# A change to a kernel

A Trainium2 kernel in Tile. Each change is traced through the code before it is run; then its result is given, and at the end why.

## The inputs

The reference program's inputs, by name, type and shape:

~~~text
x: float32 [3125, 256]
src: int32 [53125]
dst: int32 [53125]
edge_attr_3: float32 [53125, 3]
edge_type_8: int32 [53125]
L0_gnn_Wl1: float32 [256, 256]
L0_gnn_Wr1: float32 [256, 256]
L0_gnn_att1: float32 [4, 64]
L0_gnn_b1: float32 [256]
L0_gnn_Wl2: float32 [256, 256]
L0_gnn_Wr2: float32 [256, 256]
L0_gnn_att2: float32 [1, 256]
L0_gnn_b2: float32 [256]
L0_ffn_W_fx: float32 [256, 512]
L0_ffn_b_fx: float32 [512]
L0_ffn_W_x: float32 [256, 512]
L0_ffn_b_x: float32 [512]
L0_ffn_W_slice: float32 [64, 64]
L0_ffn_b_slice: float32 [64]
L0_ffn_W_q: float32 [64, 64]
L0_ffn_W_k: float32 [64, 64]
L0_ffn_W_v: float32 [64, 64]
L0_ffn_W_out: float32 [512, 256]
L0_ffn_b_out: float32 [256]
L0_ffn_temperature: float32 [1, 8, 1, 1]
L1_gnn_weight: float32 [8, 256, 256]
L1_gnn_h_bias: float32 [256]
L1_gnn_loop_weight: float32 [256, 256]
L1_ffn_W_gat: float32 [256, 16]
L1_ffn_att_src: float32 [4, 4]
L1_ffn_att_dst: float32 [4, 4]
L1_ffn_b_gat: float32 [16]
L1_ffn_ln_gamma: float32 [16]
L1_ffn_ln_beta: float32 [16]
L1_ffn_W1: float32 [4, 256, 512]
L1_ffn_b1: float32 [4, 512]
L1_ffn_W2: float32 [4, 512, 256]
L1_ffn_b2: float32 [4, 256]
L1_ffn_edge_index: int32 [2, 65536]
L2_gnn_W1: float32 [256, 256]
L2_gnn_b1: float32 [256]
L2_gnn_W2: float32 [256, 256]
L2_gnn_b2: float32 [256]
L2_ffn_router_w: float32 [32, 256]
L2_ffn_router_b: float32 [32]
L2_ffn_W1: float32 [32, 256, 64]
L2_ffn_b1: float32 [32, 64]
L2_ffn_W2: float32 [32, 64, 256]
L2_ffn_b2: float32 [32, 256]
L3_gnn_W: float32 [256, 256]
L3_gnn_a_src: float32 [8, 32]
L3_gnn_a_dst: float32 [8, 32]
L3_gnn_edge_W: float32 [256, 3]
L3_gnn_edge_b: float32 [256]
L3_gnn_bias: float32 [256]
L3_ffn_Wg: float32 [256, 8]
L3_ffn_bg: float32 [8]
L3_ffn_W1: float32 [8, 256, 1024]
L3_ffn_b1: float32 [8, 1024]
L3_ffn_W2: float32 [8, 1024, 256]
L3_ffn_b2: float32 [8, 256]
~~~

## The kernel

This version passes the check below. Parts that the changes do not touch are left out, as marked.

~~~python
import itertools
import math
from contextlib import ExitStack
from types import SimpleNamespace
import concourse.bass as bass
import concourse.tile as tile
from concourse import mybir
from concourse._compat import with_exitstack
from concourse.masks import make_identity
F32 = mybir.dt.float32
BF16 = mybir.dt.bfloat16
I32 = mybir.dt.int32
AF = mybir.ActivationFunctionType
ALU = mybir.AluOpType
AX = mybir.AxisListType
PSUM = bass.MemoryType.PSUM
DRAM = bass.MemoryType.DRAM
P = 128
D = 256
KD = D // P
N = 3125
NT = (N + P - 1) // P
NP = NT * P
# ... lines 24 to 33 left out
def parts(tc, a, k, X, XNT):
    nc = tc.nc
    dram, ident, ident_b, lane, ones = k.dram, k.ident, k.ident_b, k.lane, k.ones
    def row(ap, n, pool, name):
        t = pool.tile([P, n], F32, name=name)
        nc.sync.dma_start(t, bass.AP(tensor=ap.tensor, offset=ap.offset, ap=[[0, P], [1, n]]))
        return t
# ... lines 41 to 52 left out
    def root_from(s, v, r, least):
        nc.vector.tensor_scalar_max(s, s, least)
        nc.vector.reciprocal(r, s)
        nc.vector.tensor_mul(r, r, v)
        nc.vector.tensor_add(s, s, r)
        nc.vector.tensor_scalar(s, s, 0.5, least, op0=ALU.mult, op1=ALU.max)
        nc.vector.reciprocal(r, s)
# ... lines 60 to 70 left out
        with tc.tile_pool(name="ln", bufs=1) as lp:
            xn = into if into is not None else lp.tile([P, NT, D], F32, name="xn")
# ... lines 73 to 95 left out
        rec = keep.tile([parts, J, words], F32, name=name + "_rec0")
        rec_i = rec.bitcast(I32)
        s_i = sp.tile([parts, J], I32, name="s_i")
        d_i = sp.tile([parts, J], I32, name="d_i")
# ... lines 100 to 106 left out
        nc.vector.tensor_single_scalar(t_i, d_i, 7, op=ALU.logical_shift_right)
        w_f = sp.tile([parts, J], F32, name="w_f")
        nc.vector.tensor_copy(w_f, t_i)
        past = sp.tile([parts, J], F32, name="past")
        nc.vector.tensor_scalar(past, d_i, float(N), None, op0=ALU.is_ge)
        nc.vector.scalar_tensor_tensor(w_f, past, 1000.0, w_f, op0=ALU.mult, op1=ALU.add)
# ... lines 113 to 121 left out
        before = sp.tile([P, P], F32, name="before")
# ... lines 123 to 140 left out
        nc.vector.tensor_scalar(pos, w_f, float(NT), DROPPED, op0=ALU.is_ge, op1=ALU.mult)
# ... lines 142 to 151 left out
        nc.gpsimd.iota(tile_no, pattern=[[1, TW]], base=0, channel_multiplier=0,
                       allow_small_or_imprecise_dtypes=True)
# ... lines 154 to 186 left out
        src, dst = a["L1_ffn_edge_index"][0], a["L1_ffn_edge_index"][1]
# ... lines 188 to 196 left out
        rec, pos_i, win = (keep.tile(list(d.shape), d.dtype, name=f"route_{n}")
                           for n, d in zip(("rec0", "pos", "win"), k.route))
# ... lines 199 to 211 left out
    def gather(pool, table, width, idx, name="g"):
        g = pool.tile([P, width], F32, name=name)
        gather.last = nc.gpsimd.indirect_dma_start(out=g, out_offset=None, in_=table,
                                                  in_offset=bass.IndirectOffsetOnAxis(ap=idx, axis=0))
        return g
    def one_hot(pool, rec, t):
        oh = pool.tile([P, P], F32, name="oh")
# ... lines 219 to 297 left out
    def sum_edges(T, rec, win, table, idx_word, acc, width, count=False):
# ... lines 299 to 315 left out
        oh = pool.tile([P, s.shape[1], E], F32, name=name)
        at = pool.tile([P, s.shape[1]], F32, name=name + "_at")
        nc.vector.tensor_tensor(oh, s, spread(best, [P, s.shape[1], E]), ALU.not_equal)
        nc.vector.scalar_tensor_tensor(oh, oh, 1000.0, iota_e, op0=ALU.mult, op1=ALU.add)
# ... lines 320 to 324 left out
        nc.gpsimd.iota(iota_e, pattern=[[0, NT], [1, E]], base=0, channel_multiplier=0,
                       allow_small_or_imprecise_dtypes=True)
        return iota_e
    def top2_gates(pool, s, E, iota_e=None):
# ... lines 329 to 349 left out
        st = pool.tile([E, NP], F32, name=name)
# ... lines 351 to 395 left out
            wlr = gp.tile([P, KD, 2 * D], F32, name="wlr")
# ... lines 397 to 458 left out
        PR = H // 2
# ... lines 460 to 528 left out
            at = sc.tile([P, PR, C], F32, name="at")
# ... lines 530 to 593 left out
        R = 8
# ... lines 595 to 627 left out
    def gat_gates(gc, O, hg, tmp, rows, iota_e=None):
        H, C = 4, 4
        HC, n = H * C, O.shape[1]
        S = [P, n, HC]
# ... lines 632 to 735 left out
        E, H = 32, 64
        PR = E // 2
# ... lines 738 to 783 left out
    def layer_gat_attr(rec, win, T):
# ... lines 785 to 788 left out
        with tc.tile_pool(name="ac", bufs=1) as ac:
# ... lines 790 to 798 left out
            M = ac.tile([P, NT, H], F32, name="M")
# ... lines 800 to 820 left out
                    att = pool.tile([4, P], F32, name="att")
# ... lines 822 to 843 left out
    def layer_moe():
        E = 8
        with tc.tile_pool(name="fc", bufs=1) as fc:
# ... lines 847 to 849 left out
            with tc.tile_pool(name="fps", bufs=2, space=PSUM) as fps:
# ... lines 851 to 857 left out
def general(tc, a, out, k):
    nc = tc.nc
    with tc.tile_pool(name="gconst", bufs=1) as const:
        X = const.tile([P, NT, D], F32, name="X")
# ... lines 862 to 876 left out
        deg = const.tile([P, NT], F32, name="deg")
        rec, win, T = f.sort_edges("edges", const, a["src"], a["dst"], 125, main_extra)
# ... lines 879 to 892 left out
E = 53125
EP = 125
EJ = E // EP
RW = 6
C4 = 4
def profile():
# ... lines 899 to 903 left out
    for g in range(NT):
        d = 1
        while True:
            tail = max(1.0 - sum(p[:d]), 0.0)
            c = N * tail
# ... lines 909 to 913 left out
KS = profile()
OFF = [sum(KS[:g]) for g in range(NT)]
TOT = sum(KS)
DC = KS[0] + 3
GD = 20
BATCH = 5
RJ = 512
RQ = N // 25
R1W = 568
R1S = R1W + 16
RC = 16
RSUB = 144
R2W = 520
KR = [n - 1 for n in KS]
OFFR = [sum(KR[:g]) for g in range(NT)]
TOTR = sum(KR)
# ... lines 930 to 936 stand in the diff
    return nc.gpsimd.indirect_dma_start(out=out_, out_offset=None, in_=table, in_offset=index(idx))
def scatter(tc, group, table, idx, in_, **bounds):
    s = tc.nc.gpsimd.indirect_dma_start(out=table, out_offset=index(idx), in_=in_, in_offset=None, **bounds)
    tc.declare_no_dep(s.ins, group=group, reason="each node has a row of its own")
    tc.add_to_no_dep_group(group, s.ins)
def pipeline(tc, seq, bufs, lead, fetch, steps, tail, beside=None, pace=2):
    at = SimpleNamespace(fetched=0, step=0, live=0, tails=[])
    n = len(seq)
    def turn():
        for _ in range(2):
# ... lines 947 to 951 left out
        if at.step < at.fetched or at.fetched == n:
            for j, step in enumerate(steps):
# ... lines 954 to 961 left out
        for t in list(at.tails):
            done = next(t, None)
# ... lines 964 to 972 left out
    ET = mybir.EngineType
    with tc.manual_schedule(engines={ET.PE, ET.Activation, ET.DVE}):
        with tc.manual_schedule(engines={ET.Pool, ET.SP}):
# ... lines 976 to 979 left out
def with_scores(nc, pool, w, att_r, H, name):
    C = D // H
    t = pool.tile([P, KD, D], F32, name=name)
    for k in range(KD):
        v = w[:, k, :].rearrange("p (h c) -> p h c", h=H)
        tv = t[:, k, :].rearrange("p (h c) -> p h c", h=H)
        nc.vector.tensor_mul(tv, v[:, :, :C], att_r.rearrange("p (h c) -> p h c", h=H))
        nc.vector.tensor_reduce(v[:, :, C:], tv, AX.X, ALU.add)
        nc.vector.tensor_scalar(v[:, :, C:], v[:, :, C:], 0.6, None, op0=ALU.mult)
def norm_stats(nc, f, pool, xs, name):
    n = len(xs)
    st = pool.tile([P, n, 6], F32, name=name + "_st")
    mv = pool.tile([P, n, 2], F32, name=name + "_mv")
    for i, x in enumerate(xs):
        nc.vector.bn_stats(st[:, i, :], x)
        nc.vector.bn_aggr(mv[:, i, :], st[:, i, :])
    var = pool.tile([P, n], F32, name=name + "_var")
    nc.vector.tensor_scalar_add(var, mv[:, :, 1], 1e-5)
    return mv, f.root(pool, var, [P, n], 1e-12, name)
# ... lines 999 to 1005 left out
def by_degree(tc, k, pool, psum, name, cls, total, slots, record, table, bad, ranks=None, into=None):
    nc = tc.nc
    R, M = cls.shape[0], cls.shape[1]
    cls_f = pool.tile([P, DC], F32, name="cls_f")
    nc.gpsimd.iota(cls_f, pattern=[[1, DC]], base=0, channel_multiplier=0, allow_small_or_imprecise_dtypes=True)
    before = pool.tile([P, P], F32, name="before")
# ... lines 1012 to 1016 left out
    S = [R, DC, M]
    oh = pool.tile(S, F32, name="oh0")
# ... lines 1019 to 1063 left out
        for _ in range(4):
            yield 0
def turned_round(nc, k, pool, psum, rank_i, record, into, first):
    R, M = rank_i.shape[0], rank_i.shape[1]
# ... lines 1068 to 1095 left out
    ps = psum(5 * NT)
# ... lines 1097 to 1109 left out
        at = pool.tile([P, 1], F32, name="tr_p")
        nc.gpsimd.iota(at, pattern=[[0, 1]], base=g * P, channel_multiplier=1, allow_small_or_imprecise_dtypes=True)
        nc.vector.scalar_tensor_tensor(at, at, float(first), at, op0=ALU.is_ge, op1=ALU.mult)
        nc.vector.tensor_tensor(into_i[:, g, 0:1], into_i[:, g, 0:1], at, ALU.add)
    yield 0
def route_keys(tc, a, k, pool, bad):
    nc = tc.nc
    k.keys_d = k.dram.tile([P, RJ + P], I32, name="keys_d")
    k.route_n = k.dram.tile([P, 1], F32, name="route_n")
    key = pool.tile([P, RJ + P], I32, name="rk")
    s_i = pool.tile([P, RJ], I32, name="rk_s")
    d_i = pool.tile([P, RJ], I32, name="rk_d")
    u = pool.tile([P, RJ], I32, name="rk_u")
    for t, i in ((s_i, 0), (d_i, 1)):
        nc.sync.dma_start(t, a["L1_ffn_edge_index"][i].rearrange("(p j) -> p j", j=RJ))
    nc.gpsimd.iota(u, pattern=[[0, RJ // P], [1, P]], base=0, channel_multiplier=0)
    nc.gpsimd.iota(key[:, RJ : RJ + RQ + 1], pattern=[[-25, RQ + 1]], base=3400, channel_multiplier=0)
    nc.vector.memset(key[:, RJ + RQ + 1 :], 0)
    here = pool.tile([P, RJ], F32, name="rk_h")
    nc.vector.tensor_scalar(here, d_i, float(N), None, op0=ALU.is_lt)
    n = pool.tile([P, 1], F32, name="rk_n")
    nc.vector.tensor_reduce(n, here, AX.X, ALU.add)
    nc.sync.dma_start(k.route_n, n)
    nc.vector.tensor_scalar(bad, n, float(R1W - RQ - 1), None, op0=ALU.is_gt)
    nc.vector.tensor_scalar(d_i, d_i, 3200.0, -1.0, op0=ALU.min, op1=ALU.mult)
    nc.vector.tensor_scalar(key[:, :RJ], d_i, 3400.0, None, op0=ALU.add)
    nc.vector.tensor_single_scalar(key, key, 19, op=ALU.logical_shift_left)
    nc.vector.tensor_scalar_min(s_i, s_i, N - 1)
    nc.vector.tensor_single_scalar(s_i, s_i, 7, op=ALU.logical_shift_left)
    nc.vector.tensor_tensor(s_i, s_i, u, ALU.bitwise_or)
    nc.vector.tensor_tensor(key[:, :RJ], key[:, :RJ], s_i, ALU.bitwise_or)
    nc.vector.memset(u, 2 ** 19 - 1)
    nc.vector.tensor_tensor(key[:, RJ : RJ + RQ + 1], key[:, RJ : RJ + RQ + 1], u[:, : RQ + 1], ALU.bitwise_or)
    nc.sync.dma_start(k.keys_d, key)
# ... lines 1144 to 1149 left out
            nc.vector.match_replace(out=keys, in_to_replace=top, in_values=keys, imm_value=-1.0)
            yield 0
def marks(nc, sorted_, marks_, n, at):
    for c in list(range(0, n - 8, 8)) + [n - 8]:
        nc.vector.max_index(out=at[:, c : c + 8], in_max=marks_[:, c : c + 8], in_values=sorted_)
        yield 0
def prologue(tc, a, k):
# ... lines 1157 to 1163 stand in the diff
            tc.tile_pool(name="prp", bufs=1, space=PSUM) as prp, \
            tc.tile_pool(name="prq", bufs=2, space=PSUM) as prq:
        d_i = pr.tile([EP, EJ], I32, name="d_i")
        nc.sync.dma_start(d_i, a["dst"].rearrange("(p j) -> p j", j=EJ))
        nx = pr.tile([EP - 1, 1], I32, name="nx")
# ... lines 1169 to 1251 stand in the diff
        nc.vector.memset(ends[:, EJ - 1 :], 1.0)
        nc.vector.tensor_tensor(ends[:, : EJ - 1], d_i[:, 1:], d_i[:, :-1], ALU.is_gt)
        nc.vector.tensor_tensor(ends[: EP - 1, EJ - 1 :], nx, d_i[: EP - 1, EJ - 1 :], ALU.is_gt)
        nc.vector.tensor_tensor(ends, ends, own, ALU.is_gt)
# ... lines 1256 to 1294 stand in the diff
    q = ctx.enter_context(tc.tile_pool(name="q", bufs=1))
# ... lines 1296 to 1312 stand in the diff
    live = q.tile([P, TOT], F32, name="live")
    slot = q.tile([P, KS[0]], F32, name="slot")
    nc.gpsimd.iota(slot, pattern=[[1, KS[0]]], base=0, channel_multiplier=0,
                   allow_small_or_imprecise_dtypes=True)
    zeros = q.tile([P, W1], F32, name="zeros")
    nc.vector.memset(zeros, 0.0)
    zero = zeros[0:1, :D]
    def pid(g):
        return PRi[:, g, 0:1]
    def table_of(name, width, rows=NP + 1):
        t = dram.tile([rows, width], F32, name=name)
        nc.sync.dma_start(t[NP : NP + 1, :], zero[:, :width])
        return t
    def batches():
        return [range(b, b + BATCH) for b in range(0, NT, BATCH)]
    def to_columns(pool, psum, x, into, plus=0.0):
        ps = psum.tile([P, KD, P], F32, name="tps", bufs=2)
        for c in range(KD):
            nc.tensor.transpose(ps[:, c, :], x[:, c * P : (c + 1) * P], ident)
        nc.scalar.activation(into, ps, AF.Copy, bias=plus)
    def norm_pieces(pool, psum, gs, into=None, then=()):
        n = len(gs)
        st = pool.tile([P, n, 6], F32, name="ln_st")
        mv = pool.tile([P, n, 2], F32, name="ln_mv")
        var, s_, r = (pool.tile([P, n], F32, name="ln_" + k_) for k_ in ("var", "s", "r"))
        for i, g in enumerate(gs):
            nc.vector.bn_stats(st[:, i, :], X[:, g, :])
# ... lines 1340 to 1345 left out
        xns, pss = {}, {}
        def scaled(g):
            i = g - gs[0]
            xns[g] = into[:, g, :] if into is not None else pool.tile([P, D], F32, name="xn")
            nc.vector.tensor_scalar(xns[g], X[:, g, :], mv[:, i, 0:1], r[:, i : i + 1],
                                    op0=ALU.subtract, op1=ALU.mult)
# ... lines 1352 to 1360 left out
        for _ in norm_pieces(pool, psum, gs, into):
# ... lines 1362 to 1373 left out
    def expert_places(pool, psum, ohs, n_exp, rows, T, pos_i, real=None):
        M = NT * len(ohs)
        S = [P, n_exp, M]
        oh = pool.tile(S, F32, name="pl_oh")
# ... lines 1378 to 1385 left out
        before = pool.tile([P, P], F32, name="pl_before")
# ... lines 1387 to 1399 left out
        n_f = pool.tile([P, n_exp], F32, name="pl_nf")
# ... lines 1401 to 1403 left out
        base = pool.tile([P, n_exp], F32, name="pl_base")
# ... lines 1405 to 1417 left out
        TW = -(-T // WG) * WG
        tile_no = pool.tile([1, TW], F32, name="pl_no")
        nc.gpsimd.iota(tile_no, pattern=[[1, TW]], base=0, channel_multiplier=0,
                       allow_small_or_imprecise_dtypes=True)
        past = pool.tile([1, TW, n_exp], F32, name="pl_past")
# ... lines 1423 to 1437 left out
        nc.gpsimd.iota(lane_p, pattern=[[0, 1]], base=0, channel_multiplier=1, allow_small_or_imprecise_dtypes=True)
        ps = psum.tile([P, 3 * n], F32, name="sb_ps", bufs=1)
# ... lines 1440 to 1479 left out
    def weigh(pool, psum, g, L, H, tiles, own=0, exps=None, bias=None):
        K = KS[g]
# ... lines 1482 to 1489 left out
        E = L
        if H == 4:
            E = exps(g, K * H).rearrange("p (k h) -> p k h", h=H)
# ... lines 1493 to 1504 left out
        held = []
# ... lines 1506 to 1511 left out
        todo = list(zip(chunks(g), tiles))
# ... lines 1513 to 1536 left out
    def gat(H, table, own_rows, att, fixed, expo, gp, mp, sp, psum, opened, finish, beside=None, ranked=0,
            bias=None):
        W = D + H
        C = D // H
        st = {}
        att_row = fixed[:, :W]
        nc.vector.memset(att_row, 1.0)
        nc.scalar.copy(att_row.rearrange("p (h c) -> p h c", h=H)[:, :, :C], att.rearrange("p (h c) -> p h c", h=H))
# ... lines 1545 to 1547 left out
        if H == 1:
            exps = expo[:, :P]
            nc.scalar.copy(exps, ident)
        def fetch(g, c, n, last):
            if c == 0:
                for a_ in range(g, min(g + 2, NT)):
                    if a_ not in st:
                        st[a_] = SimpleNamespace(R=own_rows(a_), tiles={})
            t = st[g].tiles[c] = gp.tile([P, C4, W + ranked], F32, name="gt")
            for s in range(n - last):
                gather(nc, t[:, s, :], table, recs_i[:, OFF[g] + c + s, 0:1])
        def own(g, c, n, last):
            if c == 0:
# ... lines 1561 to 1567 stand in the diff
                                 st[g].R[1][:, None, :].to_broadcast([P, n, W]))
            v = m[:, :n, :].rearrange("p s w -> p (s w)").rearrange("p (h c) -> p h c", h=n * H)[:, :, :C]
            nc.scalar.activation(v, v, AF.Abs)
            ms[g, c] = m
        def score(g, c, n, last):
            m, L = ms.pop((g, c)), st[g].L[:, c : c + n, :]
            nc.vector.tensor_mul(m[:, :n, :], m[:, :n, :], att_row[:, None, :].to_broadcast([P, n, W]))
# ... lines 1575 to 1579 left out
            if ranked:
                nc.scalar.copy(recs_i[:, OFF[g] + c : OFF[g] + c + n, 0], st[g].tiles[c][:, :n, W])
        ms = {}
        def tail(g):
            if H == 1:
                yield 0
            yield from weigh(sp, psum, g, st[g].L, H, list(st[g].tiles.values()), 1, exps, bias)
            st.pop(g)
            yield from finish(g, *weighed.pop(g))
        pipeline(tc, all_chunks(), gbufs, 8, fetch, (own, add, score), tail, beside)
    def plain_sum(table, idx, gp, psum, start, tail, beside=None):
        accs, tiles = {}, {}
        def fetch(g, c, n, last):
            t = tiles[g, c] = gp.tile([P, C4, D], F32, name="gt")
# ... lines 1594 to 1606 left out
    TILES, at = [], 0
# ... lines 1608 to 1614 left out
    TB = -(-at // P)
# ... lines 1616 to 1619 left out
    with tc.tile_pool(name="ep", bufs=1) as pool:
        NJ = max(n for _, n, _ in TILES)
        firsts = pool.tile([P, GD, NJ], F32, name="ep_first")
        for g, (w, _, _) in enumerate(TILES):
            nc.gpsimd.iota(firsts[:, g, :], pattern=[[w, NJ]], base=w, channel_multiplier=0,
                           allow_small_or_imprecise_dtypes=True)
        j_f = pool.tile([P, 1], F32, name="ep_j")
        nc.gpsimd.iota(j_f, pattern=[[0, 1]], base=0, channel_multiplier=1, allow_small_or_imprecise_dtypes=True)
        past = pool.tile([P, GD, NJ], F32, name="ep_past")
        nc.vector.tensor_scalar(past, firsts, j_f, None, op0=ALU.is_le)
# ... lines 1630 to 1641 left out
        for g, (w, _, _) in enumerate(TILES):
# ... lines 1643 to 1649 left out
    def edge_columns(wp, pool):
        W = pool.tile([P, TB, 2, P], F32, name="em_w")
        nc.vector.memset(W, 512.0)
        for g, (w, n, at) in enumerate(TILES):
            e = w * KS[g]
            full, rest = P // w, P % w * KS[g]
            rows = slots_of(g).rearrange("(s m) -> s m", s=2)
# ... lines 1657 to 1663 left out
        nc.gpsimd.iota(columns, pattern=[[1, 256]], base=0, channel_multiplier=0,
                       allow_small_or_imprecise_dtypes=True)
# ... lines 1666 to 1674 left out
        w, n, at = TILES[g]
# ... lines 1676 to 1684 left out
        w, n, _ = TILES[g]
# ... lines 1686 to 1719 left out
        at = keys[:, :P].bitcast(mybir.dt.uint32)
# ... lines 1721 to 1723 left out
        n_f = keys[:, 2 * P : 3 * P]
        nc.vector.tensor_sub(n_f[:, :RQ], at_f[:, 1 : RQ + 1], at_f[:, :RQ])
        nc.vector.tensor_scalar_add(n_f[:, :RQ], n_f[:, :RQ], -1.0)
        base = keys[:, 3 * P : 3 * P + 1]
        nc.gpsimd.iota(base, pattern=[[0, 1]], base=1, channel_multiplier=R1S, allow_small_or_imprecise_dtypes=True)
        nc.vector.tensor_scalar(at_f[:, :RQ], at_f[:, :RQ], base, None, op0=ALU.add)
        yield 0
        ps = psum.tile([P, W1], F32, name="lr", bufs=2)[:RQ, : 2 * P]
# ... lines 1732 to 1744 left out
    def route_merge(pool, psum, pieces, G):
        Gi = G.bitcast(I32)
        S = [RQ, P, RC]
        n = pool.tile([RQ, P], F32, name="rm_n")
        nc.vector.tensor_copy(n, pieces[:, 1, :])
        bad = pool.tile([P, 5], F32, name="rm_bad")
# ... lines 1751 to 1767 left out
        ps = psum(2)
        nc.tensor.matmul(ps, ones, count, start=True, stop=True)
# ... lines 1770 to 1774 left out
        nc.gpsimd.iota(local, pattern=[[0, 1]], base=2 - 3400 + 24, channel_multiplier=25,
                       allow_small_or_imprecise_dtypes=True)
        t_i = pool.tile(S, I32, name="rm_t")
        u = pool.tile(S, I32, name="rm_u")
        nc.gpsimd.iota(u, pattern=[[RC, P], [1, RC]], base=0, channel_multiplier=0)
# ... lines 1780 to 1815 left out
        at = pool.tile([RQ, 32], mybir.dt.uint32, name="rm_at")
# ... lines 1817 to 1819 left out
        deg = pool.tile([RQ, 25], F32, name="rm_deg")
        nc.vector.tensor_sub(deg, at_f[:, 1:], at_f[:, :25])
        nc.vector.tensor_scalar_add(deg, deg, -1.0)
        base = pool.tile([P, 1], F32, name="rm_base")
        nc.gpsimd.iota(base, pattern=[[0, 1]], base=1, channel_multiplier=R2W, allow_small_or_imprecise_dtypes=True)
        nc.vector.tensor_scalar(at_f, at_f, base[:RQ, :], None, op0=ALU.add)
        ids = pool.tile([P, 25], F32, name="rm_ids")
        nc.gpsimd.iota(ids, pattern=[[1, 25]], base=0, channel_multiplier=25, allow_small_or_imprecise_dtypes=True)
# ... lines 1828 to 1833 left out
        cls = pool.tile([RQ, 25], F32, name="rm_cls")
        nc.vector.tensor_scalar(cls, deg, 1.0, float(DC - 1), op0=ALU.add, op1=ALU.min)
        nc.vector.tensor_scalar_max(cls, cls, 0.0)
        yield from by_degree(tc, k, pool, psum, "perm2", cls, N, KR, (ids[:RQ, :], at_f[:, :25], deg), None,
                             bad[:, 2:3], None, (PR2, N))
        ps = psum(5)
        nc.tensor.matmul(ps, ones, bad, start=True, stop=True)
# ... lines 1841 to 1845 left out
    T2 = dram.tile([NP, W1], F32, name="T2")
    R2 = dram.tile([NT, P, 2 * W1], F32, name="R2")
    gbufs = 14
    with tc.tile_pool(name="gg", bufs=gbufs) as gp, tc.tile_pool(name="gm", bufs=3) as mp, \
            tc.tile_pool(name="gs", bufs=3) as sp, tc.tile_pool(name="gw", bufs=1) as wp, \
# ... lines 1851 to 1853 left out
        att1 = f.row(a["L0_gnn_att1"], D, wp, "att1")
        att2 = f.row(a["L0_gnn_att2"], D, wp, "att2")
        b1 = f.row(a["L0_gnn_b1"], D, wp, "b1")
        b2 = f.row(a["L0_gnn_b2"], D, wp, "b2")
        wlr = wp.tile([P, 2, KD, W1], F32, name="wlr2")
        for s, n in enumerate(("Wl2", "Wr2")):
            nc.sync.dma_start(wlr[:, s, :, :D], a["L0_gnn_" + n].rearrange("(k p) n -> p k n", p=P))
            with_scores(nc, wp, wlr[:, s], att2, 1, "ws")
        for r in (att1, att2):
# ... lines 1863 to 1875 stand in the diff
        def finish1(g, acc, den):
            e = sp.tile([P, D], F32, name="e", bufs=2)
            nc.scalar.activation(e, acc, AF.Relu, scale=-1.0)
            nc.scalar.activation(e, e, AF.Exp, scale=-1.0)
            yield 0
            h = sp.tile([P, D], F32, name="h")
            nc.vector.scalar_tensor_tensor(h, acc, 0.0, e, op0=ALU.max, op1=ALU.add)
# ... lines 1883 to 1886 left out
            for s in range(2):
                ps = psum.tile([P, W1], F32, name="lr", bufs=2)
                for c in range(KD):
                    nc.tensor.matmul(ps, ht[:, c, :], wlr[:, s, c, :], start=(c == 0), stop=(c == KD - 1))
# ... lines 1891 to 1894 left out
        gat(4, k.T1, own_rows1, att1, fixed, expo, gp, mp, sp, psum, opened1, finish1, ranked=1,
            bias=b1)
        nc.vector.tensor_scalar(live, pen, 1.0 / BIG, 1.0, op0=ALU.mult, op1=ALU.add)
        z = wp.tile([P, KD, D], F32, name="ws").rearrange("p k d -> p (k d)")[:, :TOT]
        nc.vector.scalar_tensor_tensor(z, recs_i[:, :, 0], 8.0, recs_i[:, :, 1], op0=ALU.mult, op1=ALU.add)
        nc.vector.tensor_scalar(z, z, float(-8 * NP), None, op0=ALU.add)
        nc.vector.tensor_mul(z, z, live)
        nc.vector.tensor_scalar(relz, z, float(8 * NP), None, op0=ALU.add)
        def own_rows2(g):
            R = sp.tile([P, 2, W1], F32, name="R", bufs=5)
# ... lines 1905 to 1920 left out
    with tc.tile_pool(name="rt", bufs=1) as rt_pool:
# ... lines 1922 to 1926 left out
        H, C, INNER = 8, 64, 512
        PP = H // 2
        with tc.tile_pool(name="sc", bufs=1) as sc:
# ... lines 1930 to 1950 left out
            with tc.tile_pool(name="tkp", bufs=1, space=PSUM) as tkp, tc.tile_pool(name="sk", bufs=2) as sk:
# ... lines 1952 to 2549 left out
    with tc.tile_pool(name="ag", bufs=abufs) as gp, tc.tile_pool(name="am", bufs=2) as mp, \
# ... lines 2551 to 2672 left out
        def tail(g):
            L = Ls.pop(g)
# ... lines 2675 to 2702 left out
    with tc.tile_pool(name="fc", bufs=1) as fc, tc.tile_pool(name="fw", bufs=2) as fw, \
            tc.tile_pool(name="fx", bufs=2) as fx, tc.tile_pool(name="fps", bufs=2, space=PSUM) as fps:
# ... lines 2705 to 2740 left out
        ld, xt, ht, ys = {}, {}, {}, {}
# ... lines 2742 to 2758 left out
        def turn_rows3(j):
            xt[j] = fx.tile([P, KD, R3], F32, name="xt")
# ... lines 2761 to 2776 left out
        def given_back3(j):
            _, _, _, w2, b2 = ld.pop(j)
# ... lines 2779 to 2799 left out
        for b, gs in enumerate(batches()):
            y = fx.tile([P, 2, BATCH, D], F32, name="y", bufs=2)
            for i, engine in enumerate((nc.sync, nc.scalar)):
                r = i * NP + gs[0] * P
                engine.dma_start(y[:, i, :, :], top_out[r : r + BATCH * P, :].rearrange("(t p) d -> p t d", p=P))
            for g in gs:
# ... lines 2806 to 2808 left out
                scatter(tc, "out", out, pid(g), X[:, g, :], bounds_check=N - 1, oob_is_err=False)
@with_exitstack
def tile_network(ctx: ExitStack, tc: tile.TileContext, a: dict, out: bass.AP):
    nc = tc.nc
    const = ctx.enter_context(tc.tile_pool(name="const", bufs=1))
    k = SimpleNamespace(dram=ctx.enter_context(tc.tile_pool(name="dram", bufs=1, space=DRAM)))
    k.ident = const.tile([P, P], F32, name="ident")
    make_identity(nc, k.ident)
    k.ident_b = const.tile([P, P], BF16, name="ident_b")
    nc.vector.tensor_copy(k.ident_b, k.ident)
    k.lane = const.tile([P, P], F32, name="lane")
    nc.gpsimd.iota(k.lane, pattern=[[1, P]], base=0, channel_multiplier=0,
# ... lines 2821 to 2826 stand in the diff
    v = nc.values_load(k.flag[0:1, 0:1], min_val=0, max_val=1)
    with tc.If(v == 0) as c:
        quick(tc, a, out, k)
    with c.Else():
        pass
_INS = """x src dst edge_attr_3 edge_type_8 L0_gnn_Wl1 L0_gnn_Wr1 L0_gnn_att1 L0_gnn_b1 L0_gnn_Wl2 L0_gnn_Wr2
L0_gnn_att2 L0_gnn_b2 L0_ffn_W_fx L0_ffn_b_fx L0_ffn_W_x L0_ffn_b_x L0_ffn_W_slice L0_ffn_b_slice L0_ffn_W_q
# ... lines 2834 to 2839 left out
_OUT = ((N, D), "float32")
# ... lines 2841 to 2861 left out
~~~

## The check

Each version is built for the chip and then run in the instruction-level simulator with its race detector on. The run must end, and the outputs must be finite and agree with the reference within bounds. A version can fail by a data race, a semaphore race, a deadlock, NaN or inf, wrong values, a read of memory that it has not written, or a refusal by the build. The simulator fills memory that was never written with NaN and refuses most reads of bytes that still belong to an earlier tile. Tile gives a tile its slot at its first write; tiles of one tag take their slots in the order in which the code first writes them, while other ready work may be reordered; a deadlock over slots is found when the kernel is built.

## Change 1, to the kernel above

~~~diff
--- before.py
+++ after.py
@@ -930,7 +930,7 @@
 W4 = D + 4
 W1 = D + 1
 W5 = W4 + 1
-RR = W5 + W4 + D
+RR = W4 + W4 + D
 def index(ap):
     return bass.IndirectOffsetOnAxis(ap=ap, axis=0)
 def gather(nc, out_, table, idx):
@@ -1157,7 +1157,6 @@
     nc, dram, ident, ones = tc.nc, k.dram, k.ident, k.ones
     f = parts(tc, a, k, None, None)
     k.rec_d = dram.tile([E + 48, RW], F32, name="rec_d")
-    k.perm_d = dram.tile([NP, 4], F32, name="perm_d")
     k.T1 = dram.tile([NP, W5], F32, name="T1")
     k.R1 = dram.tile([NP, RR], F32, name="R1")
     with tc.tile_pool(name="pr", bufs=1) as pr, tc.tile_pool(name="prw", bufs=3) as prw, \
@@ -1169,83 +1168,184 @@
         nc.sync.dma_start(nx, a["dst"].rearrange("(p j) -> p j", j=EJ)[1:, 0:1])
         X = pr.tile([P, NT, D], F32, name="X0")
         nc.vector.memset(X[:, NT - 1, :], 0.0)
-        nc.scalar.dma_start(X[:, : NT - 1, :], a["x"][: (NT - 1) * P, :].rearrange("(t p) d -> p t d", p=P))
+        for b in range(0, NT, BATCH):
+            e = min(b + BATCH, NT - 1)
+            nc.scalar.dma_start(X[:, b:e, :], a["x"][b * P : e * P, :].rearrange("(t p) d -> p t d", p=P))
         nc.scalar.dma_start(X[:LAST, NT - 1, :], a["x"][(NT - 1) * P :, :])
-        n_f = pr.tile([P, NT], F32, name="n_f")
-        nc.gpsimd.iota(n_f, pattern=[[P, NT]], base=0, channel_multiplier=1,
-                       allow_small_or_imprecise_dtypes=True)
-        first = pr.tile([EP, 1], F32, name="first")
-        nc.vector.tensor_copy(first, d_i[:, 0:1])
-        diag = pr.tile([EP, EP], F32, name="diag")
-        nc.vector.tensor_scalar(diag, ident[:EP, :EP], first, None, op0=ALU.mult)
-        fps = prp.tile([P, P], F32, name="s_ps", bufs=2)[:, :EP]
-        nc.tensor.matmul(fps, ones[:EP, :], diag, start=True, stop=True)
-        lt = pr.tile([P, NT, EP], F32, name="lt")
-        nc.vector.tensor_tensor(lt, fps[:, None, :].to_broadcast([P, NT, EP]),
-                                n_f[:, :, None].to_broadcast([P, NT, EP]), ALU.is_lt)
-        r_f = pr.tile([P, NT], F32, name="r_f")
-        nc.vector.tensor_reduce(r_f, lt, AX.X, ALU.add)
-        nc.vector.tensor_scalar(r_f, r_f, -1.0, 0.0, op0=ALU.add, op1=ALU.max)
-        r_i = pr.tile([P, NT], I32, name="r_i")
-        nc.vector.tensor_copy(r_i, r_f)
-        S = pr.tile([P, NT + 1], F32, name="S")
-        nc.vector.memset(S[:, NT:], float(E))
-        for b in range(0, NT, BATCH):
-            less = prw.tile([P, BATCH, EJ], F32, name="less", bufs=2)
-            for i in range(BATCH):
-                t = b + i
-                rows = prw.tile([P, EJ], I32, name="rows", bufs=6)
-                gather(nc, rows, a["dst"].rearrange("(p j) -> p j", j=EJ), r_i[:, t : t + 1])
-                nc.vector.tensor_scalar(less[:, i, :], rows, n_f[:, t : t + 1], None, op0=ALU.is_lt)
-            nc.vector.tensor_reduce(S[:, b : b + BATCH], less, AX.X, ALU.add)
-        nc.vector.scalar_tensor_tensor(S[:, :NT], r_f, float(EJ), S[:, :NT], op0=ALU.mult, op1=ALU.add)
-        up = pr.tile([P, P], F32, name="up")
-        nc.vector.memset(up, 0.0)
-        nc.vector.tensor_copy(up[:, : P - 1], ident[:, 1:])
-        wrap = pr.tile([P, P], F32, name="wrap")
-        nc.vector.memset(wrap, 0.0)
-        nc.vector.tensor_copy(wrap[:, P - 1 :], ident[:, 0:1])
-        nps = prp.tile([P, P], F32, name="s_ps", bufs=2)[:, :NT]
-        nc.tensor.matmul(nps, up, S[:, :NT], start=True, stop=False)
-        nc.tensor.matmul(nps, wrap, S[:, 1:], start=False, stop=True)
-        real = pr.tile([P, NT], F32, name="real")
-        nc.vector.tensor_scalar(real, n_f, float(N), None, op0=ALU.is_lt)
-        deg = pr.tile([P, NT], F32, name="deg0")
-        nc.vector.tensor_sub(deg, nps, S[:, :NT])
-        nc.vector.tensor_mul(deg, deg, real)
-        past = pr.tile([P, NT], F32, name="past")
-        nc.vector.scalar_tensor_tensor(past, deg, 48.0, S[:, :NT], op0=ALU.add, op1=ALU.add)
-        cls = pr.tile([P, NT], F32, name="cls")
-        nc.vector.tensor_scalar(cls, deg, 1.0, float(DC - 1), op0=ALU.add, op1=ALU.min)
-        nc.vector.tensor_mul(cls, cls, real)
-        bad = pr.tile([P, 6], F32, name="bad")
-        nc.vector.memset(bad, 0.0)
-        ranks = pr.tile([P, NT], F32, name="ranks")
-        for _ in by_degree(tc, k, pr, lambda n: prp.tile([P, P], F32, name="s_ps", bufs=2)[:, :n], "perm", cls,
-                           NP, KS, (n_f, past, deg), k.perm_d, bad[:, 0:1], ranks):
-            pass
-        fall = pr.tile([EP, EJ - 1], F32, name="fall")
-        nc.vector.tensor_tensor(fall, d_i[:, 1:], d_i[:, :-1], ALU.is_lt)
-        nc.vector.tensor_reduce(bad[:EP, 1:2], fall, AX.X, ALU.add)
-        nc.vector.tensor_tensor(bad[: EP - 1, 2:3], nx, d_i[: EP - 1, EJ - 1 :], ALU.is_lt)
-        route_keys(tc, a, k, pr, bad[:, 3:4])
-        rec = pr.tile([EP, EJ, RW], F32, name="rec0")
-        rec_i = rec.bitcast(I32)
+        att = f.row(a["L0_gnn_att1"], D, pr, "att1")
+        wlr = pr.tile([P, 2, KD, W4], F32, name="wlr1")
+        for s, n in enumerate(("Wl1", "Wr1")):
+            for c in range(KD):
+                nc.sync.dma_start(wlr[:, s, c, :].rearrange("p (h c) -> p h c", h=4)[:, :, : D // 4],
+                                  a["L0_gnn_" + n][c * P : (c + 1) * P, :].rearrange("p (h c) -> p h c", h=4))
         s_i = pr.tile([EP, EJ], I32, name="s_i")
         nc.sync.dma_start(s_i, a["src"].rearrange("(p j) -> p j", j=EJ))
         ty = pr.tile([EP, EJ], I32, name="ty")
         nc.sync.dma_start(ty, a["edge_type_8"].rearrange("(p j) -> p j", j=EJ))
         at = pr.tile([EP, EJ, 3], F32, name="attr")
         nc.sync.dma_start(at, a["edge_attr_3"].rearrange("(p j) w -> p j w", j=EJ))
+        nn = pr.tile([EP, NP], F32, name="nn")
+        nc.gpsimd.iota(nn, pattern=[[1, NP]], base=0, channel_multiplier=0, allow_small_or_imprecise_dtypes=True)
+        n_f = pr.tile([P, NT], F32, name="n_f")
+        nc.gpsimd.iota(n_f, pattern=[[P, NT]], base=0, channel_multiplier=1,
+                       allow_small_or_imprecise_dtypes=True)
+        most = pr.tile([P, NT], F32, name="most")
+        for g in range(NT):
+            nc.gpsimd.memset(most[:, g : g + 1], float(E + 48 - KS[g]))
+        many = pr.tile([P, NT], F32, name="many")
+        for g in range(NT):
+            nc.gpsimd.memset(many[:, g : g + 1], float(KS[g]))
+        start = pr.tile([EP, 1], F32, name="start")
+        nc.gpsimd.iota(start, pattern=[[0, 1]], base=0, channel_multiplier=EJ, allow_small_or_imprecise_dtypes=True)
         zero = pr.tile([1, 48 * RW], F32, name="zero")
         nc.gpsimd.memset(zero, 0.0)
         nc.sync.dma_start(k.rec_d[:48, :].rearrange("(o r) w -> o (r w)", o=1), zero)
-        nc.vector.tensor_scalar_min(s_i, s_i, N - 1)
+        rec = pr.tile([EP, EJ, RW], F32, name="rec0")
+        rec_i = rec.bitcast(I32)
+        nc.gpsimd.tensor_scalar_min(s_i, s_i, N - 1)
         nc.gpsimd.tensor_copy(rec_i[:, :, 0], s_i)
         nc.gpsimd.tensor_copy(rec_i[:, :, 1], ty)
-        nc.scalar.copy(rec[:, :, 2:5], at)
+        nc.gpsimd.tensor_copy(rec[:, :, 2:5], at)
         nc.gpsimd.memset(rec[:, :, 5:], 1.0)
         nc.sync.dma_start(k.rec_d[48:, :].rearrange("(p j) w -> p j w", j=EJ), rec)
+        d_f = pr.tile([EP, EJ], F32, name="d_f")
+        first = pr.tile([EP, 1], F32, name="first")
+        follow = pr.tile([EP, 1], F32, name="follow")
+        real = pr.tile([P, NT], F32, name="real")
+        less = pr.tile([P, NT, EJ], BF16, name="less")
+        S = pr.tile([P, NT + 1], F32, name="S")
+        oh = pr.tile([EP, NP], F32, name="rows_oh")
+        base = prp.tile([P, NT], F32, name="base")
+        mv = pr.tile([P, NT, 2], F32, name="ln0_mv")
+        r = pr.tile([P, NT], F32, name="ln0_r")
+        rows, xns = {}, {}
+        def chosen(b):
+            c = slice(b * BATCH * P, (b + 1) * BATCH * P)
+            nc.vector.tensor_scalar(oh[:, c], nn[:, c], follow, None, op0=ALU.is_le)
+            nc.vector.scalar_tensor_tensor(oh[:, c], nn[:, c], first, oh[:, c], op0=ALU.is_gt, op1=ALU.mult)
+        def row(t):
+            rows[t] = prq.tile([P, EJ], F32, name="rows")
+            nc.tensor.matmul(rows[t], oh[:, t * P : (t + 1) * P], d_f, start=True, stop=True)
+            nc.tensor.matmul(base[:, t : t + 1], oh[:, t * P : (t + 1) * P], start, start=True, stop=True)
+        def smaller(t):
+            nc.vector.tensor_scalar(less[:, t, :], rows.pop(t), n_f[:, t : t + 1], None, op0=ALU.is_lt)
+        def counted(b):
+            b = slice(b * BATCH, (b + 1) * BATCH)
+            nc.vector.tensor_reduce(S[:, b], less[:, b, :], AX.X, ALU.add)
+        def stats(b):
+            st = prw.tile([P, BATCH, 6], F32, name="ln0_st")
+            var, s_ = (prw.tile([P, BATCH], F32, name="ln0_" + n) for n in ("var", "s"))
+            g = slice(b * BATCH, (b + 1) * BATCH)
+            for i in range(BATCH):
+                nc.vector.bn_stats(st[:, i, :], X[:, b * BATCH + i, :])
+            for i in range(BATCH):
+                nc.vector.bn_aggr(mv[:, b * BATCH + i, :], st[:, i, :])
+            nc.vector.tensor_scalar_add(var, mv[:, g, 1], 1e-5)
+            nc.scalar.activation(s_, var, AF.Sqrt)
+            return s_, var, r[:, g]
+        def scaled(t):
+            xns[t] = prw.tile([P, D], F32, name="xn0")
+            nc.vector.tensor_scalar(xns[t], X[:, t, :], mv[:, t, 0:1], r[:, t : t + 1],
+                                    op0=ALU.subtract, op1=ALU.mult)
+        def both_rows(t):
+            x = xns.pop(t)
+            ps = prq.tile([P, KD, P], F32, name="tp0")
+            for c in range(KD):
+                nc.tensor.transpose(ps[:, c, :], x[:, c * P : (c + 1) * P], ident)
+            xt = prw.tile([P, KD, P], F32, name="xt0")
+            nc.scalar.copy(xt, ps)
+            rr = prw.tile([P, 2, W4], F32, name="rr0")
+            for s in range(2):
+                ps = prp.tile([P, W4], F32, name="lr0", bufs=2)
+                for c in range(KD):
+                    nc.tensor.matmul(ps, xt[:, c, :], wlr[:, s, c, :], start=(c == 0), stop=(c == KD - 1))
+                nc.scalar.copy(rr[:, s, :], ps)
+            nc.sync.dma_start(k.R1[t * P : (t + 1) * P, : 2 * W4], rr.rearrange("p s w -> p (s w)"))
+            nc.sync.dma_start(k.T1[t * P : (t + 1) * P, :W4], rr[:, 0, :])
+        ET = mybir.EngineType
+        with tc.manual_schedule(engines={ET.PE, ET.Activation, ET.DVE}):
+            nc.vector.tensor_copy(d_f, d_i)
+            nc.vector.tensor_copy(first, d_i[:, 0:1])
+            nc.vector.memset(first[0:1, :], -1.0)
+            nc.vector.memset(follow, 1e6)
+            nc.vector.tensor_copy(follow[: EP - 1, :], nx)
+            chosen(0)
+            for t in range(2):
+                row(t)
+            for b in range(NT // BATCH):
+                if b < NT // BATCH - 1:
+                    chosen(b + 1)
+                ln = stats(b)
+                if b == 0:
+                    nc.vector.tensor_scalar(real, n_f, float(N), None, op0=ALU.is_lt)
+                    for s in range(2):
+                        with_scores(nc, pr, wlr[:, s], att, 4, f"ws{s}")
+                for i in range(BATCH):
+                    t = b * BATCH + i
+                    smaller(t)
+                    if i == 1:
+                        f.root_from(*ln, 1e-12)
+                    if i > 1:
+                        scaled(t - 2)
+                    if t + 2 < NT:
+                        row(t + 2)
+                    if t >= BATCH + 3:
+                        both_rows(t - BATCH - 3)
+                counted(b)
+                for i in range(BATCH - 2, BATCH):
+                    scaled(b * BATCH + i)
+            todo = iter(range(NT - BATCH - 3, NT))
+        up = pr.tile([P, P], F32, name="up")
+        nc.gpsimd.memset(up, 0.0)
+        nc.gpsimd.tensor_copy(up[:, : P - 1], ident[:, 1:])
+        wrap = pr.tile([P, P], F32, name="wrap")
+        nc.gpsimd.memset(wrap, 0.0)
+        nc.gpsimd.tensor_copy(wrap[:, P - 1 :], ident[:, 0:1])
+        bad = pr.tile([P, 6], F32, name="bad")
+        nc.gpsimd.memset(bad, 0.0)
+        ranks = pr.tile([P, NT], F32, name="ranks")
+        deg = pr.tile([P, NT], F32, name="deg0")
+        past = pr.tile([P, NT], F32, name="past")
+        cls = pr.tile([P, NT], F32, name="cls")
+        s_ps = lambda n: prp.tile([P, P], F32, name="s_ps")[:, :n]
+        with tc.manual_schedule(engines={ET.PE, ET.Activation, ET.DVE}):
+            nc.vector.memset(S[:, NT:], float(E))
+            nc.vector.tensor_add(S[:, :NT], S[:, :NT], base)
+            nps = s_ps(NT)
+            nc.tensor.matmul(nps, up, S[:, :NT], start=True, stop=False)
+            nc.tensor.matmul(nps, wrap, S[:, 1:], start=False, stop=True)
+            nc.vector.tensor_sub(deg, nps, S[:, :NT])
+            nc.vector.tensor_mul(deg, deg, real)
+            nc.vector.scalar_tensor_tensor(past, deg, 48.0, S[:, :NT], op0=ALU.add, op1=ALU.add)
+            nc.vector.tensor_scalar(cls, deg, 1.0, float(DC - 1), op0=ALU.add, op1=ALU.min)
+            nc.vector.tensor_mul(cls, cls, real)
+            ranking = by_degree(tc, k, pr, s_ps, "perm", cls, NP, KS, (n_f, past, deg), None, bad[:, 0:1], ranks,
+                                (k.PR, NP))
+            for i, _ in enumerate(ranking):
+                if i % 2:
+                    t = next(todo, None)
+                    if t is not None:
+                        both_rows(t)
+            PRi = k.PR.bitcast(I32)
+            ends_at = pr.tile([P, NT], F32, name="ends_at")
+            nc.vector.tensor_copy(ends_at, PRi[:, :, 1])
+            nc.vector.tensor_sub(ends_at, ends_at, many)
+            nc.vector.tensor_scalar_max(ends_at, ends_at, 0.0)
+            nc.vector.tensor_tensor(k.begins, ends_at, most, ALU.min)
+            nc.vector.tensor_sub(k.blank, many, k.PR[:, :, 2])
+            for t in todo:
+                both_rows(t)
+        for g in range(NT):
+            gather(nc, k.recs[:, OFF[g] : OFF[g] + KS[g], :].rearrange("p k w -> p (k w)"), k.rec_d,
+                   k.begins[:, g : g + 1])
+        nc.scalar.dma_start(k.T1.rearrange("(t p) w -> p t w", p=P)[:, :, W4], ranks)
+        for b in range(0, NT, BATCH):
+            nc.scalar.dma_start(k.R1[b * P : (b + BATCH) * P, 2 * W4 :].rearrange("(t p) d -> p t d", p=P),
+                                X[:, b : b + BATCH, :])
+        fall = pr.tile([EP, EJ - 1], F32, name="fall")
+        nc.vector.tensor_tensor(fall, d_i[:, 1:], d_i[:, :-1], ALU.is_lt)
+        nc.vector.tensor_reduce(bad[:EP, 1:2], fall, AX.X, ALU.add)
+        nc.vector.tensor_tensor(bad[: EP - 1, 2:3], nx, d_i[: EP - 1, EJ - 1 :], ALU.is_lt)
         own = pr.tile([EP, EJ], F32, name="own")
         nc.vector.tensor_tensor(own, s_i, d_i, ALU.is_equal)
         ends = pr.tile([EP, EJ], F32, name="ends")
@@ -1256,39 +1356,13 @@
         nc.vector.tensor_reduce(bad[:EP, 4:5], ends, AX.X, ALU.add)
         nc.vector.scalar_tensor_tensor(real, deg, 0.5, real, op0=ALU.is_lt, op1=ALU.mult)
         nc.vector.tensor_reduce(bad[:, 5:6], real, AX.X, ALU.add)
-        bps = prp.tile([P, P], F32, name="s_ps", bufs=2)[:, :6]
+        route_keys(tc, a, k, pr, bad[:, 3:4])
+        bps = s_ps(6)
         nc.tensor.matmul(bps, ones, bad, start=True, stop=True)
         bsum = pr.tile([P, 1], F32, name="bsum")
         nc.vector.tensor_reduce(bsum, bps, AX.X, ALU.add)
         nc.vector.tensor_scalar_min(bsum, bsum, 1.0)
         nc.vector.tensor_copy(k.flag, bsum[0:1, :])
-        att = f.row(a["L0_gnn_att1"], D, pr, "att1")
-        wlr = pr.tile([P, 2, KD, W4], F32, name="wlr1")
-        for s, n in enumerate(("Wl1", "Wr1")):
-            for c in range(KD):
-                nc.sync.dma_start(wlr[:, s, c, :].rearrange("p (h c) -> p h c", h=4)[:, :, : D // 4],
-                                  a["L0_gnn_" + n][c * P : (c + 1) * P, :].rearrange("p (h c) -> p h c", h=4))
-            with_scores(nc, pr, wlr[:, s], att, 4, f"ws{s}")
-        mv, r = norm_stats(nc, f, pr, [X[:, t, :] for t in range(NT)], "ln0")
-        for t in range(NT):
-            xn = prw.tile([P, D], F32, name="xn0")
-            nc.vector.tensor_scalar(xn, X[:, t, :], mv[:, t, 0:1], r[:, t : t + 1],
-                                    op0=ALU.subtract, op1=ALU.mult)
-            ps = prq.tile([P, KD, P], F32, name="tp0")
-            for c in range(KD):
-                nc.tensor.transpose(ps[:, c, :], xn[:, c * P : (c + 1) * P], ident)
-            xt = prw.tile([P, KD, P], F32, name="xt0")
-            nc.scalar.copy(xt, ps)
-            rr = prw.tile([P, RR], F32, name="rr0")
-            for s in range(2):
-                ps = prq.tile([P, W4], F32, name="lr0")
-                for c in range(KD):
-                    nc.tensor.matmul(ps, xt[:, c, :], wlr[:, s, c, :], start=(c == 0), stop=(c == KD - 1))
-                nc.scalar.copy(rr[:, s * W5 : s * W5 + W4], ps)
-            nc.gpsimd.tensor_copy(rr[:, W4:W5], ranks[:, t : t + 1])
-            nc.gpsimd.tensor_copy(rr[:, W5 + W4 :], X[:, t, :])
-            nc.sync.dma_start(k.R1[t * P : (t + 1) * P, :], rr)
-            nc.sync.dma_start(k.T1[t * P : (t + 1) * P, :], rr[:, :W5])
 @with_exitstack
 def quick(ctx: ExitStack, tc: tile.TileContext, a: dict, out: bass.AP, k):
     nc, dram, ident, ident_b, ones = tc.nc, k.dram, k.ident, k.ident_b, k.ones
@@ -1296,17 +1370,10 @@
     X = q.tile([P, NT, D], F32, name="X")
     XNT = q.tile([P, KD, NP], F32, name="XNT")
     f = parts(tc, a, k, X, XNT)
-    PR = q.tile([P, NT, 4], F32, name="PR")
-    nc.sync.dma_start(PR, k.perm_d.rearrange("(t p) w -> p t w", p=P))
+    PR, blank, recs = k.PR, k.blank, k.recs
     PRi = PR.bitcast(I32)
-    many = q.tile([P, NT], F32, name="many")
-    for g in range(NT):
-        nc.gpsimd.memset(many[:, g : g + 1], float(KS[g]))
-    begins = q.tile([P, NT], I32, name="begins")
-    nc.vector.tensor_tensor(begins, PRi[:, :, 1], many, ALU.subtract)
-    blank = q.tile([P, NT], F32, name="blank")
-    nc.vector.tensor_sub(blank, many, PR[:, :, 2])
-    recs = q.tile([P, TOT, RW], F32, name="recs")
+    own_rank = q.tile([P, NT], F32, name="own_rank")
+    nc.gpsimd.iota(own_rank, pattern=[[P, NT]], base=0, channel_multiplier=1, allow_small_or_imprecise_dtypes=True)
     recs_i = recs.bitcast(I32)
     pen = q.tile([P, TOT], F32, name="pen")
     relz = q.tile([P, TOT], I32, name="relz")
@@ -1561,7 +1628,9 @@
                 opened(g)
                 st[g].L = sp.tile([P, KS[g], H], F32, name="L", bufs=4)
             if last:
-                nc.scalar.copy(st[g].tiles[c][:, n - 1, :], st[g].R[0])
+                nc.scalar.copy(st[g].tiles[c][:, n - 1, :W], st[g].R[0])
+                if ranked:
+                    nc.scalar.copy(st[g].tiles[c][:, n - 1, W:], own_rank[:, g : g + 1])
         def add(g, c, n, last):
             m = st[g].m = mp.tile([P, C4, W], F32, name="m")
             nc.vector.tensor_add(m[:, :n, :], st[g].tiles[c][:, :n, :W],
@@ -1863,13 +1932,12 @@
             nc.vector.tensor_scalar(r, r, 0.4, None, op0=ALU.mult)
         def own_rows1(g):
             o, K = OFF[g], KS[g]
-            gather(nc, recs[:, o : o + K, :].rearrange("p k w -> p (k w)"), k.rec_d, begins[:, g : g + 1])
             R = sp.tile([P, RR], F32, name="R", bufs=5)
             gather(nc, R, k.R1, pid(g))
             nc.vector.tensor_scalar(pen[:, o : o + K], slot[:, :K], blank[:, g : g + 1], -BIG,
                                     op0=ALU.is_lt, op1=ALU.mult)
-            xs[g] = R[:, W5 + W4 :]
-            return R[:, :W5], R[:, W5 : W5 + W4]
+            xs[g] = R[:, 2 * W4 :]
+            return R[:, :W4], R[:, W4 : 2 * W4]
         xs = {}
         def opened1(g):
             nc.scalar.copy(X[:, g, :], xs.pop(g))
@@ -2821,6 +2889,10 @@
                    allow_small_or_imprecise_dtypes=True)
     k.ones = const.tile([P, P], F32, name="ones")
     nc.vector.memset(k.ones, 1.0)
+    k.PR = const.tile([P, NT, 4], F32, name="PR")
+    k.blank = const.tile([P, NT], F32, name="blank")
+    k.begins = const.tile([P, NT], I32, name="begins")
+    k.recs = const.tile([P, TOT, RW], F32, name="recs")
     k.flag = const.tile([1, 1], I32, name="flag")
     k.flag2 = const.tile([1, 1], I32, name="flag2")
     prologue(tc, a, k)
~~~

### Trace

1. Hunks in order.
 - `RR = W4 + W4 + D`: the R1 row shrinks from 777 to 776 floats, and the own left row loses its rank word.
 - Prologue head: `k.perm_d` goes.
 - Prologue body: x is loaded in batches. The indirect row gathers are replaced by `chosen`, `row`, `smaller` and `counted`, with PSUM tags `rows`, `base`, `tp0`, `lr0`, `s_ps`. LayerNorm is batched (`stats`, `scaled`, `both_rows`) with prw tags `ln0_st`, `ln0_var`, `ln0_s`, `xn0`, `xt0`, `rr0`. Two `tc.manual_schedule` blocks cover PE, Activation and DVE. `by_degree` now writes into `k.PR`, and the records are gathered in the prologue.
 - Prologue tail: `route_keys` moves down, `bps` uses `s_ps(6)`, and the old projection loop goes.
 - `quick`: PR, blank and recs come from `k`; `own_rank` is new.
 - `gat.own`: the rank word is copied from `own_rank`.
 - `own_rows1`: the record gather is removed and the slices move to 2*W4.
 - `tile_network`: PR, blank, begins and recs are allocated in const.

2. Do the new R1 slices agree? W4 = 260 and RR = 520 + 256 = 776. `rr` is [P, 2, 260], written to R1[:, :520]; X goes to R1[:, 520:]. The reader takes R[:, :260], R[:, 260:520] and R[:, 520:]. T1 gets columns 0 to 259 from `rr[:, 0, :]`, and column 260 from `ranks`. The ranges tile both rows completely.

3. Own row in the gather tile: width W + ranked = 261. `[:, n - 1, :W]` takes 260 words from R[0], and `W:` takes one word from `own_rank[:, g : g + 1]`. The iota gives 128*g + p, the position of the row in the sorted order that `pid(g)` selects. Both destination words are written before `score` copies word W.

4. Chunk selection: is exactly one partition chosen for each n? `oh` is first[p] < n <= follow[p], where follow[p] = first[p+1], first[0] = -1 and follow[124] = 1e6. For n = 0 partition 0 or a single later boundary applies; for n = 3199 the last partition applies. The intervals are adjacent and disjoint for sorted input. `nc.vector.memset(follow, 1e6)` precedes the copy into its first 124 rows. The count is `less` plus 425*p from `start`, the same quantity as the removed `r_f * EJ`.

5. PSUM: `rows` is 425*4 = 1700 bytes, one bank, two slots; `tp0` is 1024 bytes padded to one bank, two slots. prp holds `base` 1, `lr0` 2 and `s_ps` 1. The sum is 2 + 2 + 1 + 2 + 1 = 8 banks, which fits. `base` takes one column per matmul, each with start=True. The Trainium skill's PSUM page says that this flag clears bits, not data, so earlier columns survive, and nothing accumulates across them. `tensor_add(S, S, base)` has one PSUM input, which is legal on VectorE.

6. `less` is bf16 with values 0 and 1, and its reduction goes to fp32 `S`. GpSimd's new operations (`tensor_scalar_min(s_i...)`, memsets, copies of ident) touch only SBUF. Legal operands throughout.

7. Slot use of `rows` in the first manual block. Before the loop row(0) and row(1) fill both slots. At trip t, `smaller(t)` reads rows[t], and then `row(t + 2)` writes the same slot. So row(10) on PE needs smaller(8) on DVE. At b = 0 `chosen(1)` comes before row(5), so the one-hot is there. This tag is balanced in itself.

8. Slot use of `xn0`. The pool is `tc.tile_pool(name="prw", bufs=3)`, and the tile is `xns[t] = prw.tile([P, D], F32, name="xn0")` with no bufs of its own: three slots. A slot is released only by the transposes in `both_rows(t)`, which start with `x = xns.pop(t)`. How far ahead does `scaled` run?
 - b = 0: i = 2, 3, 4 give scaled(0), scaled(1), scaled(2). After `counted(0)`, `for i in range(BATCH - 2, BATCH)` gives scaled(3) and scaled(4).
 - No `both_rows` is written in b = 0, because `if t >= BATCH + 3` needs t >= 8.
 - b = 1: t = 7 gives scaled(5). t = 8 gives smaller(8), scaled(6), row(10), both_rows(0).
 Seven xn0 tiles are therefore written before the first is consumed. A middle trip, t = 13, has the same lag: both_rows(5) follows scaled(11). At the last batch's end, tiles 17 to 24 wait for `todo`, eight live tiles. Three slots cannot hold them in the written order.

9. Can another order save it? The block is `tc.manual_schedule(engines={ET.PE, ET.Activation, ET.DVE})`; its body is not printed. Its name and its use in `pipeline`, with hand-placed lags here, show it as keeping those engines in the written order. Under that order:
 - DVE: scaled(3) needs the slot of xns[0]; it stands before chosen(2), stats(1) and smaller(8).
 - That slot is released by both_rows(0)'s transposes on PE, which stand after row(10).
 - row(10) waits for the slot of rows[8], which smaller(8) on DVE must read first.
 - smaller(8) stands behind scaled(3) on DVE.
 The cycle is scaled(3) -> both_rows(0) -> row(10) -> smaller(8) -> scaled(3). Even row(5) through row(9) cannot all pass: row(7) needs smaller(5), also behind scaled(3). No data value matters; every run has it.

10. Does any other prw tag do the same? `ln0_st`, `ln0_var` and `ln0_s` are used once per batch, and each is consumed within its batch by `root_from` at i = 1. `xt0` and `rr0` are written and drained inside `both_rows`. `tp0` and `lr0` likewise. None adds a second cycle.

11. LayerNorm order: `stats(b)` returns s_, var and r, in the order that `root_from(s, v, r, least)` takes. `scaled(t - 2)` starts at i = 2, after `root_from` at i = 1, and the two trailing tiles come after it as well. X[:, 24, :] is zeroed before its 53 real rows are loaded. `with_scores` runs at b = 0, before the first both_rows. Values are defined before use.

12. Moved reads: `k.begins`, `k.blank` and `k.PR` are written in the second block, before the gathers into `k.recs`; the tile tracking sees const tiles. `ends_at` is clamped below at 0 and above at E + 48 - KS[g], so K rows of `rec_d` stay within its 53173. The inner part of `by_degree` that fills `into` is left out. Removing `perm_d` leaves no printed reader of it.

13. Space: new prologue tiles of note are nn 12800, rows_oh 12800 and less 21250 bytes, while lt (12500), the old less (17000) and rows (10200) go. X0 is 25600 and rec0 10200. The visible total stays well below 208 KiB, though TOT and the omitted tiles prevent an exact sum.

14. Weighing: the arithmetic, layouts and banks trace cleanly. The `xn0` tag has three slots against seven tiles written before the first release, inside a block with a fixed order across PE and DVE, and that cycle does not depend on timing. It would be met at the build, before any simulation. The forecast is a deadlock over slots; the remaining doubt is the unprinted behaviour of `manual_schedule`.

Verdict before the run: it deadlocks (chance of passing: 5 in 100).

### Result

The version deadlocked.

~~~text
DeadlockException: Deadlock detected!
Tile rows_297 (needed by I-298, InstMatmult from kernel.py::1228) is waiting for a slot of tag 'rows' (without tag= or offset=, a tile's tag is its name) of pool 'prq' (bufs=2); all of that tag's slots are held by rows_265, rows_271.
Tile xn0_275 (needed by I-276, InstTensorScalarPtr from kernel.py::1248) is waiting for a slot of tag 'xn0' (without tag= or offset=, a tile's tag is its name) of pool 'prw' (bufs=3); all of that tag's slots are held by xn0_257, xn0_263, xn0_269.
If the tiles on a line above must be live at the same time, raise bufs= for their tag or give some of them another tag.
  line 2930, in kernel: with tile.TileContext(nc) as tc:
~~~

## Trying a fix

Steps 8 and 9 found it: `xn0_275` waits while `xn0_257`, `xn0_263` and `xn0_269` hold prw's three slots, and `rows_297` waits behind `rows_265` and `rows_271`. The repair must supply eight `xn0` slots, the count step 8 reaches, keeping the written lag.

~~~diff
--- before.py
+++ after.py
@@ -1245,5 +1245,5 @@
             return s_, var, r[:, g]
         def scaled(t):
-            xns[t] = prw.tile([P, D], F32, name="xn0")
+            xns[t] = prw.tile([P, D], F32, name="xn0", bufs=8)
             nc.vector.tensor_scalar(xns[t], X[:, t, :], mv[:, t, 0:1], r[:, t : t + 1],
                                     op0=ALU.subtract, op1=ALU.mult)
~~~

From batch 1 on, each batch ends with 5b + 5 tiles scaled and 5b - 3 consumed, so eight live tiles are the peak and `todo` frees the last eight. Seven would still block scaled(9). Five more slots cost 5120 bytes per partition, which likely fits. The remaining risk is a fault hidden behind this one, such as the single `s_ps` slot in the left-out part of `by_degree`. Chance of passing: 83 in 100.

The patched version passed the check.

The run confirms that eight `xn0` slots end the deadlock; the patched version was not run on a chip. The patch cures the fault and keeps the written lag, at 5120 more bytes per partition. The pass also clears the risk named for `s_ps`, a guess at left-out lines. That seven slots fail was not run. A shorter lag, with `if t >= BATCH + 3`, `both_rows(t - BATCH - 3)` and the start of `todo` changed together, would need fewer slots.

## Why change 1 failed

The rule comes from the message: a tile waits until a slot of its tag is free. Where each engine keeps its written order, the build therefore deadlocks when the release of a slot stands behind work that waits for the write that needs the slot. Seven tiles are written before the first release here, but eight are live at the end of batch 1, so the first release alone does not give the number of slots. Before the change, each `xn` was written and transposed in the same trip of its loop, outside any manual block, so no lag had to be held in slots.

On a chip. The build stops while the instructions are being ordered, so no program exists and nothing reaches a chip.

The trace in hindsight. The forecast was right, and steps 8 and 9 decided it. Step 9 also named the pair where the message stops, `row(7)` and `smaller(5)`.

Two details are false, and neither bears on the verdict. Step 10 says that `root_from` consumes `ln0_st`, but `bn_aggr` inside `stats` does; `root_from` takes `ln0_s`, `ln0_var` and the slice of `r`. Step 4 allows a later boundary for n = 0, but partition 0 is always the one chosen there, since first[0] = -1 and no later first value is below 0.

Step 9 inferred the fixed order from the name `manual_schedule` and its use, and the message supports that reading. Step 12 left the inner part of `by_degree` open, and step 13 formed no full space total. The patched version passes with those lines unchanged and with a larger `xn0`, which settles both for the check.

To carry over. When a loop inside a manually ordered block is pipelined by hand, count for each tag the most tiles live at once over the whole loop, in written order, and compare with `bufs`. Where the count is larger, check whether the release that the blocked write needs stands behind work that waits, directly or through another engine, for that write.
